# A change to a kernel

A Trainium2 kernel in raw Bass. Each change is traced through the code before it is run; then its result is given, and at the end why.

## The inputs

The reference program's inputs, by name, type and shape:

~~~text
x: float32 [64, 32, 512]
cond_128: float32 [64, 128]
fside_S_0: float32 [32]
L0_cond_W0: float32 [128, 128]
L0_cond_b0: float32 [128]
L0_cond_W1: float32 [128, 128]
L0_cond_b1: float32 [128]
L0_cond_W2: float32 [128, 8]
L0_cond_b2: float32 [8]
L0_cond_weight: float32 [8, 32, 32, 1]
L0_cond_bias_k: float32 [8, 32]
L0_attn_Wq: float32 [512, 512]
L0_attn_Wkv: float32 [512, 32]
L0_attn_Wo: float32 [512, 512]
L0_cond2_weight: float32 [32, 8, 9]
L0_cond2_c_weight: float32 [32, 128]
L0_ffn_W_org: float32 [512, 512]
L0_ffn_lora_down: float32 [8, 512, 64]
L0_ffn_lora_up: float32 [8, 64, 512]
L0_ffn_lora_keys: float32 [8, 128]
L0_ffn_Wq: float32 [128, 512]
~~~

## The kernel

This version passes the check below. Parts that the changes do not touch are left out, as marked.

~~~python
import concourse.bass as bass
from concourse import mybir
from contextlib import ExitStack
F32 = mybir.dt.float32
F32R = mybir.dt.float32r
ALU = mybir.AluOpType
ACT = mybir.ActivationFunctionType
AX = mybir.AxisListType
P = 128
BATCH, SEQ, DIM = 64, 32, 512
TOK = BATCH * SEQ
GROUPS = 8
GT = TOK // GROUPS
GB = GT // SEQ
NQ = GT // P
PH = DIM // P
HEADS, HD = 32, 16
HC = P // HD
PAIRS = GB // 2
EXPERTS, RANK = 8, 64
MIX = 8
HI, LO = 0, 1
# ... lines 23 to 34 left out
def build(nc, x_d, start_d, keep_d, kvc_d, w_d, swap_d, out_d):
    ctx = ExitStack()
    with ctx:
# ... lines 38 to 41 left out
        W = {n: sb(n, [P, 2, PH, DIM], F32R) for n in WEIGHTS}
# ... lines 43 to 46 left out
        o_h = sb("o_h", [P, 2, PH, GT], F32R)
        q_x = sb("q_x", [P, 2, PH * GT], F32R)
        kdiag = sb("kdiag", [P, 2, HC, GT], F32R)
        vdiag = sb("vdiag", [P, 2, GB, 2, 4, HD], F32R)
        probsT = sb("probsT", [P, 2, GB, HC, SEQ], F32R)
        xphase = sb("xphase", [P, 2, GB, P + 2], F32R)
        staging = sb("staging", [P, 3, DIM])
        xin = sb("xin", [P, NQ * DIM])
        x1 = sb("x1", [P, NQ, DIM])
        tmp = sb("tmp", [P, 2, DIM])
        soft = sb("soft", [P, 5, DIM])
        aggb = sb("aggb", [P, TOK])
# ... lines 59 to 69 left out
        coef = sb("coef", [P, 2, EXPERTS // 2, GB])
# ... lines 71 to 73 left out
        hmlp = aggb[:, 0:2 * BATCH].rearrange("p (a b) -> p a b", a=2)
        diag_att = aggb[:, DIM:DIM + BATCH // 4 * MIX]
        start = soft[:, 3:5, :].rearrange("p a b -> p (a b)")
        def st(name):
            a, b = START_AT[name]
            return start[:, a:b]
        def kp(name):
            a, b = KEEP_AT[name]
            return keep[:, a:b]
        def q_half(s, k):
            return q_x[:, s, :].rearrange("p (b c s) -> p b c s", b=GB, c=PH)[:, :, 2 * k:2 * k + 2, :]
        def av_part(half, q):
            return avbank[q][0:64].rearrange("p a (b h s) -> p (a b) h s", b=2, h=HC)[:, :, 4 * half:4 * half + 4]
        def o_part(s, half, q):
            return o_h[64 * half:64 * half + 64, s, :, q * P:(q + 1) * P].rearrange("p h (s b) -> p b h s", b=4)
# ... lines 89 to 92 left out
        ones = kp("ones")
# ... lines 94 to 99 left out
        feat, score, aux = pb("feat", 2), pb("score", 2), pb("aux", 2)
        rows = [pb(f"rows{q}") for q in range(NQ)]
        feat, sc = [feat[:, k, :] for k in range(2)], [score[:, k, :] for k in range(2)]
        row = [r[:, 0, :] for r in rows]
        small = aux[:, 1, :]
        ybank = [aux[:, 0, :], feat[0]]
        ytbank = [feat[1], aux[:, 0, :]]
        avbank = [score, aux]
# ... lines 108 to 113 left out
        zeroed = sem("zeroed")
        w_hi, w_lo, kvc_hi, kvc_lo = sem("w_hi"), sem("w_lo"), sem("kvc_hi"), sem("kvc_lo")
        mlp_mm, mlp_act, mixs_dve, mixs_exp, bank_kept = (sem("mlp_mm"), sem("mlp_act"), sem("mixs_dve"),
                                                          sem("mixs_exp"), sem("bank_kept"))
        ctx_mm, ctx_done = sem("ctx_mm"), sem("ctx_done")
        agg_outer, agg_mm, agg_done = sem("agg_outer"), sem("agg_mm"), sem("agg_done")
# ... lines 120 to 125 left out
        q_mm, q_hi, q_lo = sem("q_mm"), sem("q_hi"), sem("q_lo")
        s_mm, s_bias, s_max, s_sub, s_exp, s_sum, s_rec, s_norm, s_tr, p_hi, p_lo = (
            sem("s_mm"), sem("s_bias"), sem("s_max"), sem("s_sub"), sem("s_exp"), sem("s_sum"),
            sem("s_rec"), sem("s_norm"), sem("s_tr"), sem("p_hi"), sem("p_lo"))
        av_mm, o_hi, o_lo = sem("av_mm"), sem("o_hi"), sem("o_lo")
        wo_mm, x1_add = sem("wo_mm"), sem("x1_add")
        xph_hi, xph_lo = sem("xph_hi"), sem("xph_lo")
        y_mm, y_t, yt_mm, y_sum, y_hi, y_lo = sem("y_mm"), sem("y_t"), sem("yt_mm"), sem("y_sum"), sem("y_hi"), sem("y_lo")
        co_mm, co_dve, co_exp = sem("co_mm"), sem("co_dve"), sem("co_exp")
        h_mm, h_t, h_hi, h_lo = sem("h_mm"), sem("h_t"), sem("h_hi"), sem("h_lo")
# ... lines 136 to 147 left out
        CO = 9
        block = ctx.enter_context(nc.Block())
        @block.sync
        def _(sp):
            sp.dma_start(start[:, 0:START_N], start_d).then_inc(start_in, 16)
            def load_weight(n):
# ... lines 154 to 157 left out
                sp.dma_start(stage(n), w_d[name][:, c * DIM:(c + 1) * DIM]).then_inc(stage_in[n % SLOTS], 16)
            def spread_k(g, heads):
                sp.wait_ge(kv_hi, g + 1)
                sp.wait_ge(kv_lo, g + 1)
                for h in heads:
                    src = 32 * (h % 4)
                    sp.dma_start(kdiag[HD * h:HD * (h + 1), :, h, :].bitcast(F32),
                                 kv_hl[src:src + HD, :, :].bitcast(F32)).then_inc(k_spread, 16)
            def load_x(g):
                sp.dma_start(xin[:].rearrange("p (q c) -> p q c", q=NQ),
# ... lines 168 to 170 left out
            def by_phase(b, g=None):
                for q in range(NQ):
                    sp.wait_ge(x1_add, NQ * b + q + 1)
                    sp.dma_start(swap_rows[q], x1[:, q, :].rearrange("p (t j) -> p t j", t=PH)).then_inc(swap_out[q], 16)
                for q in range(NQ):
# ... lines 176 to 182 stand in the diff
                    sp.dma_start(out_g[:, bass.ds(b, 1), q].squeeze(1), x1[:, q, :]).then_inc(out_done[q], 16)
                for q in range(NQ):
                    sp.wait_ge(out_done[q], 16 * (b + 1))
                    if not last:
# ... lines 187 to 192 left out
            sp.wait_ge(zeroed, 3)
            spread_k(0, range(HC))
# ... lines 195 to 200 left out
            with sp.Fori(1, GROUPS - 1) as g:
                by_phase(g - 1, g)
                sp.wait_ge(xph_hi, NQ * g)
                sp.wait_ge(xph_lo, NQ * g)
                load_x(g + 1)
                store(g - 1, False)
            by_phase(GROUPS - 2, GROUPS - 1)
            store(GROUPS - 2, False)
            by_phase(GROUPS - 1)
            store(GROUPS - 1, True)
        @block.tensor
        def _(pe):
            def split_mm(out, a_hi, a_lo, b_hi, b_lo, first, last):
# ... lines 214 to 220 stand in the diff
            pe.wait_ge(mlp_act, 1)
            pe.matmul(small[:, 0:BATCH], st("w1"), hmlp[:, 0, :], start=True, stop=True).then_inc(mlp_mm, 1)
            pe.wait_ge(mlp_act, 2)
            pe.matmul(small[0:BATCH, 0:MIX], hmlp[:, 1, :], st("w2"), start=True, stop=True).then_inc(mlp_mm, 1)
            pe.wait_ge(mixs_dve, 7)
            pe.matmul(small[:, 0:NB4 * MIX], st("sel")[0:BATCH, :], diag_att[0:BATCH, :],
                      start=True, stop=True).then_inc(mlp_mm, 1)
            def agg_part(c):
                pe.wait_ge(agg_outer, c + 1)
                if c == 0:
                    pe.wait_ge(keep_in, 16)
# ... lines 232 to 238 stand in the diff
                pe.wait_ge(mix_ready, g + 1)
                for k in range(2):
                    for t in range(2 * k, 2 * k + 2):
                        for q in range(NQ):
                            at = (t % 2) * GT + q * P
                            xs = [q_x[:, s, q * DIM + t * P:q * DIM + (t + 1) * P] for s in (HI, LO)]
                            ms = [mixd[:, s, q].rearrange("p a b -> p (a b)") for s in (HI, LO)]
                            mm = split_mm(feat[k][:, at:at + P], xs[HI], xs[LO], ms[HI], ms[LO], True, True)
                    mm.then_inc(c1_mm, 1)
            def kv_and_q(g):
                pe.wait_ge(kvc_hi, 1)
                pe.wait_ge(kvc_lo, 1)
                for t in range(PH):
# ... lines 252 to 255 left out
                    mm = split_mm(small[:, 0:GT], ws[HI], ws[LO], c1_y[:, HI, t, :], c1_y[:, LO, t, :],
# ... lines 257 to 260 left out
                for c in range(PH):
                    for t in range(PH):
                        ws = [W["wq"][:, s, t, c * P:(c + 1) * P] for s in (HI, LO)]
                        at = (c % 2) * GT
                        mm = split_mm(feat[c // 2][:, at:at + GT], ws[HI], ws[LO],
                                      c1_y[:, HI, t, :], c1_y[:, LO, t, :], t == 0, t == PH - 1)
                    if c % 2:
                        mm.then_inc(q_mm, 1)
            def scores(g, p):
                if p == 0:
                    pe.wait_ge(q_hi, 2 * (g + 1))
                    pe.wait_ge(q_lo, 2 * (g + 1))
                    pe.wait_ge(k_spread, 16 * HC * (g + 1))
                if p >= 2:
                    pe.wait_ge(s_bias, PAIRS * g + p - 1)
                for b in (2 * p, 2 * p + 1):
                    qs = [q_x[:, s, b * P:(b + 1) * P] for s in (HI, LO)]
                    ks = [kdiag[:, s, :, b * SEQ:(b + 1) * SEQ] for s in (HI, LO)]
# ... lines 279 to 296 stand in the diff
                for q in range(NQ):
                    pe.wait_ge(o_hi, 2 * (NQ * b + q + 1))
                    pe.wait_ge(o_lo, 2 * (NQ * b + q + 1))
                    for c in range(PH):
                        os = [o_h[:, s, c, q * P:(q + 1) * P] for s in (HI, LO)]
                        mm = split_mm(row[q], os[HI], os[LO], W["wo"][:, HI, c, :], W["wo"][:, LO, c, :],
                                      c == 0, c == PH - 1)
                    mm.then_inc(wo_mm, 1)
            def conv(b, with_front):
                for q in range(NQ):
                    pe.wait_ge(xph_hi, NQ * b + q + 1)
                    pe.wait_ge(xph_lo, NQ * b + q + 1)
                    if q == 1 and with_front:
                        pe.wait_ge(q_hi, 2 * (b + 1) + 1)
                        pe.wait_ge(q_lo, 2 * (b + 1) + 1)
                    for k in range(3):
                        xs = [xphase[:, s, 4 * q:4 * q + 4, k:k + P] for s in (HI, LO)]
# ... lines 314 to 327 stand in the diff
                    mm = pe.matmul(small[:, 0:GB], kp("wq2")[:, t * P:(t + 1) * P], ysum[:, t, :],
                                   start=(t == 0), stop=(t == PH - 1))
                mm.then_inc(co_mm, 1)
            def coef_scores(b):
                pe.wait_ge(co_dve, CO * b + 2)
                pe.matmul(small[:, 64:64 + GB * EXPERTS], ones, co[:, 1, :], start=True, stop=True)\
                  .then_inc(co_mm, 1)
            def lora_down(b, k):
# ... lines 336 to 339 left out
                for e in (2 * k, 2 * k + 1):
                    for t in range(PH):
                        ws = [W["wd"][:, s, t, e * P:(e + 1) * P] for s in (HI, LO)]
                        at = (e % 2) * GT
                        mm = split_mm(feat[k][:, at:at + GT], ws[HI], ws[LO],
                                      c1_y[:, HI, t, :], c1_y[:, LO, t, :], t == 0, t == PH - 1)
                mm.then_inc(h_mm, 1)
            def base(b, q):
                if q == 0:
                    pe.wait_ge(w_hi, 4 * PH)
                    pe.wait_ge(w_lo, 4 * PH)
                pe.wait_ge(y_hi, NQ * b + q + 1)
                pe.wait_ge(y_lo, NQ * b + q + 1)
                for t in range(PH):
                    ys = [c1_y[:, s, t, q * P:(q + 1) * P] for s in (HI, LO)]
                    split_mm(row[q], ys[HI], ys[LO], W["worg"][:, HI, t, :], W["worg"][:, LO, t, :],
                             t == 0, False)
            def lora_up(b):
                pe.wait_ge(w_hi, 5 * PH)
                pe.wait_ge(w_lo, 5 * PH)
                for k in range(2):
                    pe.wait_ge(h_hi, 2 * b + k + 1)
                    pe.wait_ge(h_lo, 2 * b + k + 1)
                    for q in range(NQ):
                        for e in (2 * k, 2 * k + 1):
                            hs = [o_h[:, s, e, q * P:(q + 1) * P] for s in (HI, LO)]
                            mm = split_mm(row[q], hs[HI], hs[LO], W["wu"][:, HI, e, :], W["wu"][:, LO, e, :],
                                          False, e == PH - 1)
# ... lines 368 to 408 stand in the diff
        def _(act):
            def copy(out, in_):
                return act.activation(out, in_, ACT.Copy)
            act.dma_start(xin[:].rearrange("p (q c) -> p q c", q=NQ), x_g[:, 0]).then_inc(x_in, 16)
            act.dma_start(tmp[:, 0, :], kvc_d).then_inc(kvc_in, 16)
            act.dma_start(keep[:], keep_d).then_inc(keep_in, 16)
            def split_weight(n):
                act.wait_ge(stage_in[n % SLOTS], 16 * (n // SLOTS + 1))
                copy(W[WEIGHTS[n // PH]][:, HI, n % PH, :], stage(n)).then_inc(w_hi, 1)
            def x_split(g):
                act.wait_ge(x_in, 16 * (g + 1))
                copy(q_x[:, HI, :], xin[:]).then_inc(x_hi, 1)
            def aggb_copy(c):
                act.wait_ge(agg_mm, c + 1)
                copy(aggb[:, c * DIM:(c + 1) * DIM], sc[c % 2]).then_inc(agg_done, 1)
            def c1_split(g):
                for k in range(2):
                    act.wait_ge(c1_t, 2 * g + k + 1)
                    copy(c1_y[:, HI, 2 * k:2 * k + 2, :].rearrange("p a b -> p (a b)"),
                         tmp[:, k, :]).then_inc(c1_hi, 1)
            def kv_split(g):
                act.wait_ge(kv_t, g + 1)
                copy(kv_hl[:, HI, :], kvt).then_inc(kv_hi, 1)
            def q_split(g, k):
                act.wait_ge(q_mm, 2 * g + k + 1)
                copy(q_half(HI, k), feat[k].rearrange("p (c b s) -> p b c s", c=2, b=GB)).then_inc(q_hi, 1)
            def exp(g, p):
                act.wait_ge(s_sub, PAIRS * g + p + 1)
                act.activation(soft[:, p % 3, :], soft[:, p % 3, :], ACT.Exp).then_inc(s_exp, 1)
            def probs_split(g, p):
                act.wait_ge(s_tr, PAIRS * g + p + 1)
                copy(probsT[:, HI, 2 * p:2 * p + 2].rearrange("p a b c -> p (a b c)"),
                     soft[:, 3 + p % 2, :]).then_inc(p_hi, 1)
            def o_split(b):
                for q in range(NQ):
                    act.wait_ge(av_mm, NQ * b + q + 1)
                    for half in range(2):
                        copy(o_part(HI, half, q), av_part(half, q)).then_inc(o_hi, 1)
            def xph_split(b, q):
                act.wait_ge(xph_in[q], 16 * (b + 1))
                copy(xphase[:, HI, 4 * q:4 * q + 4, 1:P + 1],
                     xin[:, q * DIM:(q + 1) * DIM].rearrange("p (b j) -> p b j", b=4)).then_inc(xph_hi, 1)
            def y_split(b, q):
                act.wait_ge(yt_mm, NQ * b + q + 1)
                copy(y_part(HI, q), yt_view(q)).then_inc(y_hi, 1)
            def coef_exp(b):
# ... lines 455 to 466 stand in the diff
                kv_split(g)
                q_split(g, 0)
                xph_split(b, 0)
# ... lines 470 to 492 stand in the diff
            x_split(0)
            split_weight(2)
            act.wait_ge(mixs_dve, 3)
            act.activation(mixs[0:BATCH, 8:8 + MIX], mixs[0:BATCH, 0:MIX], ACT.Exp).then_inc(mixs_exp, 1)
            for n in range(3, 9):
                split_weight(n)
            aggb_copy(0)
# ... lines 500 to 512 stand in the diff
            x_split(1)
            exp(0, 2)
            probs_split(0, 0)
            exp(0, 3)
            probs_split(0, 1)
            probs_split(0, 2)
            probs_split(0, 3)
# ... lines 520 to 528 stand in the diff
                xph_split(b, q)
# ... lines 530 to 536 stand in the diff
                return pool.tensor_tensor(out, whole, hi.bitcast(F32), ALU.subtract)
            pool.memset(kdiag[:].bitcast(F32).rearrange("p a b c -> p (a b c)"), 0.0).then_inc(zeroed, 1)
            pool.memset(vdiag[:].bitcast(F32).rearrange("p s b z c d -> p (s b z c d)"), 0.0).then_inc(zeroed, 1)
            pool.memset(xphase[:, :, :, 0:P + 2:P + 1].bitcast(F32), 0.0).then_inc(zeroed, 1)
            def split_weight(n):
                pool.wait_ge(w_hi, n + 1)
                pool.wait_ge(w_lo, n)
                w = W[WEIGHTS[n // PH]]
                lo_of(w[:, LO, n % PH, :], stage(n), w[:, HI, n % PH, :]).then_inc(w_lo, 1)
            def x_split(g):
                pool.wait_ge(x_hi, g + 1)
                for q in range(NQ):
                    sl = slice(q * DIM, (q + 1) * DIM)
                    lo_of(q_x[:, LO, sl], xin[:, sl], q_x[:, HI, sl]).then_inc(x_lo, 1)
            def mix_product(g):
                for q in range(NQ):
                    last = pool.tensor_tensor(
# ... lines 554 to 565 left out
            def c1_split(g):
                for k in range(2):
                    pool.wait_ge(c1_hi, 2 * g + k + 1)
                    sl = [c1_y[:, s, 2 * k:2 * k + 2, :].rearrange("p a b -> p (a b)") for s in (HI, LO)]
                    lo_of(sl[LO], tmp[:, k, :], sl[HI]).then_inc(c1_lo, 1)
            def v_spread(g):
                pool.wait_ge(zeroed, 3)
                pool.wait_ge(v_tr, g + 1)
                pool.tensor_tensor(
                    vdiag[:, :, :, 0].rearrange("p s b c d -> p (s b) c d"),
                    vnat.rearrange("p (n e) -> p n e", e=2 * HD)[:, :, HD:2 * HD].unsqueeze(2)
                    .to_broadcast((P, 2 * GB, 4, HD)),
                    kp("quad").unsqueeze(1).unsqueeze(3).to_broadcast((P, 2 * GB, 4, HD)),
                    ALU.mult).then_inc(v_ready, 1)
            def heads(ap):
                return ap.rearrange("p (h k) -> p h k", k=SEQ)
            def s_subtract(g, p):
                pool.wait_ge(s_max, PAIRS * g + p + 1)
                s = heads(soft[:, p % 3, :])
                pool.tensor_tensor(s, s, smx[:, p, :].unsqueeze(2).to_broadcast((P, 2 * HC, SEQ)),
                                   ALU.subtract).then_inc(s_sub, 1)
            def s_normalize(g, p):
                pool.wait_ge(s_rec, PAIRS * g + p + 1)
# ... lines 589 to 624 stand in the diff
            for n in range(12, 16):
                split_weight(n)
            s_subtract(0, 0)
            s_subtract(0, 1)
            s_normalize(0, 0)
            s_subtract(0, 2)
            s_normalize(0, 1)
            s_subtract(0, 3)
            s_normalize(0, 2)
            s_normalize(0, 3)
            x_split(1)
            pool.wait_ge(s_tr, 2)
            mix_product(1).then_inc(mix_prod, 1)
            mix_diag(1)
            for n in range(16, NW):
# ... lines 640 to 646 stand in the diff
                s_normalize(g, 0)
                s_subtract(g, 2)
# ... lines 649 to 667 stand in the diff
            def heads(ap):
                return ap.rearrange("p (h k) -> p h k", k=SEQ)
            def split_weight(n):
                dve.wait_ge(w_hi, n + 1)
                w = W[WEIGHTS[n // PH]]
                dve.tensor_tensor(w[:, LO, n % PH, :], stage(n), w[:, HI, n % PH, :].bitcast(F32), sub)\
                   .then_inc(w_lo, 1)
            dve.wait_ge(start_in, 16)
            dve.tensor_copy(keep_bank[:], st("bank_w")).then_inc(bank_kept, 1)
            dve.wait_ge(ctx_mm, 1)
            dve.tensor_scalar(ctxb[:], sc[0][:, 0:BATCH], st("fside"), None, add).then_inc(ctx_done, 1)
            split_weight(0)
            split_weight(1)
            lg, B = mixs[0:BATCH], BATCH
            dve.wait_ge(mlp_mm, 3)
            dve.tensor_tensor(lg[:, 0:MIX], small[0:B, 0:MIX], st("b2")[0:B, :], add).then_inc(mixs_dve, 1)
# ... lines 684 to 702 left out
            def mix_reduce(g, first):
                dve.wait_ge(mix_prod, g + 1)
                dve.tensor_reduce(mix_a[:].rearrange("p q o -> p (q o)"),
                                  soft[:, 1, :].rearrange("p (n k) -> p n k", k=MIX), AX.X, add)\
                   .then_inc(mix_red, 1)
                dve.wait_ge(mix_red, g + 1)
                if not first:
                    dve.wait_ge(c1_mm, 2 * g)
                dve.tensor_copy(mix_hl[:, HI], mix_a[:]).then_inc(mix_split, 1)
                dve.wait_ge(mix_split, 2 * g + 1)
                dve.tensor_tensor(mix_hl[:, LO], mix_a[:], mix_hl[:, HI].bitcast(F32), sub).then_inc(mix_split, 1)
            dve.wait_ge(bank_kept, 1)
            for q in range(NQ):
                last = dve.tensor_tensor(
# ... lines 717 to 728 left out
            def c1_bias(g, first):
                for k in range(2):
                    if first:
                        dve.wait_ge(agg_done, 1)
                    dve.wait_ge(c1_mm, 2 * g + k + 1)
                    dve.tensor_tensor(tmp[:, k, :].rearrange("p (t n) -> p t n", t=2),
                                      feat[k].rearrange("p (t n) -> p t n", t=2),
                                      aggb[:, bass.ds(g * GT, GT)].unsqueeze(1).to_broadcast((P, 2, GT)), add)\
                       .then_inc(c1_t, 1)
            def kv(g):
                dve.wait_ge(kv_mm, g + 1)
                dve.tensor_scalar(kvt, small[:, 0:GT], kp("kvscale"), None, mult).then_inc(kv_t, 1)
                dve.wait_ge(kv_hi, g + 1)
# ... lines 742 to 752 stand in the diff
                if p == 3:
                    dve.wait_ge(s_tr, n - 2)
                elif not first:
                    dve.wait_ge(s_tr, PAIRS * g)
                s = soft[:, p % 3, :]
                dve.tensor_tensor(s.rearrange("p (b n) -> p b n", b=2), sc[p % 2].rearrange("p (b n) -> p b n", b=2),
                                  kp("alibi").unsqueeze(1).to_broadcast((P, 2, GT)), add).then_inc(s_bias, 1)
                dve.wait_ge(s_bias, n + 1)
                dve.tensor_reduce(smx[:, p, :], heads(s), AX.X, ALU.max).then_inc(s_max, 1)
            def s_total(g, p):
                n = PAIRS * g + p
                dve.wait_ge(s_exp, n + 1)
                dve.tensor_reduce(ssum[:, p, :], heads(soft[:, p % 3, :]), AX.X, add).then_inc(s_sum, 1)
                dve.wait_ge(s_sum, n + 1)
                dve.reciprocal(srec[:, p, :], ssum[:, p, :]).then_inc(s_rec, 1)
            def s_transpose(g, p, first):
                n = PAIRS * g + p
                dve.wait_ge(s_norm, n + 1)
                if not first or p >= 2:
                    dve.wait_ge(p_lo, n - 1)
                dve.transpose(soft[:, 3 + p % 2, :], soft[:, p % 3, :]).then_inc(s_tr, 1)
            def probs_rest(g, p):
# ... lines 775 to 786 stand in the diff
                    dve.wait_ge(wo_mm, NQ * b + q + 1)
                    dve.tensor_tensor(x1[:, q, :], row[q], x1[:, q, :], add).then_inc(x1_add, 1)
            def y_context(b, with_front):
                for q in range(NQ):
                    dve.wait_ge(y_mm, NQ * b + q + 1)
                    if with_front:
                        dve.wait_ge(c1_lo, 2 * (b + 2))
                        dve.wait_ge(v_ready, b + 2)
                    dve.tensor_tensor(
                        tmp[:, q, :].rearrange("p (b j) -> p b j", b=4), ybank[q].rearrange("p (b j) -> p b j", b=4),
                        ctxb[:, bass.ds(b * GB + 4 * q, 4)].unsqueeze(2).to_broadcast((P, 4, P)), add)\
                       .then_inc(y_t, 1)
            def y_rest(b, q):
                dve.wait_ge(yt_mm, NQ * b + q + 1)
                dve.wait_ge(y_hi, NQ * b + q + 1)
                dve.tensor_tensor(y_part(LO, q), yt_view(q), y_part(HI, q).bitcast(F32), sub).then_inc(y_lo, 1)
            def y_total(b):
                for q in range(NQ):
                    dve.tensor_reduce(ysum[:, :, 4 * q:4 * q + 4],
                                      ytbank[q].rearrange("p (b t o) -> p t b o", b=4, t=PH), AX.X, add)\
                       .then_inc(y_sum, 1)
            def coef_1(b):
                dve.wait_ge(co_mm, 2 * b + 1)
                dve.tensor_copy(co[:, 0, 0:GB], small[:, 0:GB]).then_inc(co_dve, 1)
                dve.wait_ge(co_dve, CO * b + 1)
                dve.tensor_tensor(co[:, 1, :].rearrange("p (b e) -> p b e", e=EXPERTS),
                                  co[:, 0, 0:GB].unsqueeze(2).to_broadcast((P, GB, EXPERTS)),
                                  kp("keysT").unsqueeze(1).to_broadcast((P, GB, EXPERTS)), mult)\
                   .then_inc(co_dve, 1)
            def coef_2(b):
                lg = small[:, 64:64 + GB * EXPERTS].rearrange("p (b e) -> p b e", e=EXPERTS)
                ex = co[:, 3, :].rearrange("p (b e) -> p b e", e=EXPERTS)
                dve.wait_ge(co_mm, 2 * b + 2)
                dve.tensor_reduce(comx[:, 0, :], lg, AX.X, ALU.max).then_inc(co_dve, 1)
                dve.wait_ge(co_dve, CO * b + 3)
                dve.tensor_tensor(co[:, 2, :].rearrange("p (b e) -> p b e", e=EXPERTS), lg,
                                  comx[:, 0, :].unsqueeze(2).to_broadcast((P, GB, EXPERTS)), sub)\
                   .then_inc(co_dve, 1)
                return ex
            def coef_3(b):
                ex = co[:, 3, :].rearrange("p (b e) -> p b e", e=EXPERTS)
                dve.wait_ge(co_exp, b + 1)
                dve.tensor_reduce(comx[:, 1, :], ex, AX.X, add).then_inc(co_dve, 1)
                dve.wait_ge(co_dve, CO * b + 5)
                dve.reciprocal(comx[:, 2, :], comx[:, 1, :]).then_inc(co_dve, 1)
                dve.wait_ge(co_dve, CO * b + 6)
                dve.tensor_tensor(ex, ex, comx[:, 2, :].unsqueeze(2).to_broadcast((P, GB, EXPERTS)), mult)\
                   .then_inc(co_dve, 1)
                dve.wait_ge(co_dve, CO * b + 7)
                pairs = co[:, 3, :].rearrange("p (b c e) -> p c b e", c=EXPERTS // 2, e=2)
                dve.tensor_scalar(coef[:, 0], pairs[:, :, :, 0], kp("even"), None, mult).then_inc(co_dve, 1)
# ... lines 838 to 854 stand in the diff
                    dve.wait_ge(xph_in[q], 16 * (b + 1))
                    dve.tensor_tensor(x1[:, q, :], row[q], x1[:, q, :], add).then_inc(out_add, 1)
# ... lines 857 to 863 stand in the diff
            s_biased(0, 2, True)
            s_total(0, 1)
            s_transpose(0, 0, True)
            s_biased(0, 3, True)
            s_total(0, 2)
            s_transpose(0, 1, True)
            probs_rest(0, 0)
            s_total(0, 3)
            s_transpose(0, 2, True)
            probs_rest(0, 1)
            s_transpose(0, 3, True)
            probs_rest(0, 2)
# ... lines 876 to 919 stand in the diff
            y_total(b)
# ... lines 921 to 927 stand in the diff
    import concourse.bacc as bacc
    from concourse.bass_utils import run_bass_kernel_spmd
    a = {k: np.asarray(v) for k, v in inputs.items()}
    f32 = np.float32
    J = DIM // PH
    def by_phase(rows):
        return rows.reshape(J, PH, -1)
    def cols_by_phase(m):
        return m.reshape(m.shape[0], J, PH).transpose(0, 2, 1).reshape(m.shape[0], DIM)
# ... lines 937 to 976 left out
    start = dict(
        sel=sel, qmask=qmask, condT=a["cond_128"].T, w0=a["L0_cond_W0"], w1=a["L0_cond_W1"], w2=a["L0_cond_W2"],
        b0=a["L0_cond_b0"].reshape(P, 1), b1=a["L0_cond_b1"].reshape(P, 1), b2=spread_rows(a["L0_cond_b2"]),
# ... lines 980 to 983 left out
    keep = dict(
# ... lines 985 to 990 left out
        ident=np.eye(P, dtype=f32))
# ... lines 992 to 1007 left out
~~~

## The check

Each version is built for the chip and then run in the instruction-level simulator with its race detector on. The run must end, and the outputs must be finite and agree with the reference within bounds. A version can fail by a data race, a semaphore race, a deadlock, NaN or inf, wrong values, a read of memory that it has not written, or a refusal by the build. The simulator fills memory that was never written with NaN and refuses most reads of bytes that still belong to an earlier tile.

## Change 1, to the kernel above

~~~diff
--- before.py
+++ after.py
@@ -176,7 +176,7 @@
                     sp.wait_ge(swap_out[q], 16 * (b + 1))
                     sp.dma_start(xin[:, q * DIM:(q + 1) * DIM], swap_cols[q]).then_inc(xph_in[q], 16)
                     if g is not None:
-                        spread_k(g, range(3) if q == 0 else range(3, HC))
+                        spread_k(g, range(1) if q == 0 else range(1, HC))
             def store(b, last):
                 for q in range(NQ):
                     sp.wait_ge(out_add, NQ * b + q + 1)
@@ -214,7 +214,6 @@
                 pe.matmul(out, a_hi, b_hi, start=first, stop=False)
                 pe.matmul(out, a_hi, b_lo, start=False, stop=False)
                 return pe.matmul(out, a_lo, b_hi, start=False, stop=last)
-            pe.wait_ge(zeroed, 3)
             pe.wait_ge(start_in, 16)
             pe.matmul(small[:, 0:BATCH], st("w0"), st("condT"), start=True, stop=True).then_inc(mlp_mm, 1)
             pe.matmul(sc[0][:, 0:BATCH], st("cwT"), st("condT"), start=True, stop=True).then_inc(ctx_mm, 1)
@@ -232,7 +231,7 @@
                     pe.wait_ge(ctx_done, 1)
                 if c >= 2:
                     pe.wait_ge(agg_done, c - 1)
-                pe.matmul(sc[c % 2], ones, soft[:, c % 2, :], start=True, stop=True).then_inc(agg_mm, 1)
+                pe.matmul(sc[c % 2], ones, aggb[:, c * DIM:(c + 1) * DIM], start=True, stop=True).then_inc(agg_mm, 1)
             def mix(g):
                 pe.wait_ge(x_hi, g + 1)
                 pe.wait_ge(x_lo, NQ * (g + 1))
@@ -279,18 +278,17 @@
                     at = (b % 2) * GT
                     mm = split_mm(sc[p % 2][:, at:at + GT], qs[HI], qs[LO], ks[HI], ks[LO], True, True)
                 mm.then_inc(s_mm, 1)
-            def attend(b):
+            def attend(b, q):
                 pe.wait_ge(v_ready, b + 1)
-                for q in range(NQ):
-                    pe.wait_ge(p_hi, PAIRS * b + 2 * q + 2)
-                    pe.wait_ge(p_lo, PAIRS * b + 2 * q + 2)
-                    for m in range(4):
-                        n = 4 * q + m
-                        vs = [vdiag[:, s, n].rearrange("p z c d -> p (z c d)") for s in (HI, LO)]
-                        ps = [probsT[:, s, n].rearrange("p a b -> p (a b)") for s in (HI, LO)]
-                        mm = split_mm(avbank[q][:, m // 2, m % 2 * GT:(m % 2 + 1) * GT],
-                                      vs[HI], vs[LO], ps[HI], ps[LO], True, True)
-                    mm.then_inc(av_mm, 1)
+                pe.wait_ge(p_hi, PAIRS * b + 2 * q + 2)
+                pe.wait_ge(p_lo, PAIRS * b + 2 * q + 2)
+                for m in range(4):
+                    n = 4 * q + m
+                    vs = [vdiag[:, s, n].rearrange("p z c d -> p (z c d)") for s in (HI, LO)]
+                    ps = [probsT[:, s, n].rearrange("p a b -> p (a b)") for s in (HI, LO)]
+                    mm = split_mm(avbank[q][:, m // 2, m % 2 * GT:(m % 2 + 1) * GT],
+                                  vs[HI], vs[LO], ps[HI], ps[LO], True, True)
+                mm.then_inc(av_mm, 1)
             def out_proj(b):
                 pe.wait_ge(w_hi, 2 * PH)
                 pe.wait_ge(w_lo, 2 * PH)
@@ -314,14 +312,13 @@
                         mm = split_mm(ybank[q], wconv[:, HI, k, :], wconv[:, LO, k, :], xs[HI], xs[LO],
                                       k == 0, k == 2)
                     mm.then_inc(y_mm, 1)
-            def transpose_y(b, with_front):
-                for q in range(NQ):
-                    pe.wait_ge(y_t, NQ * b + q + 1)
-                    if q == 0 and with_front:
-                        pe.wait_ge(q_lo, 2 * (b + 1) + 2)
-                    for m in range(4):
-                        mm = pe.transpose(ytbank[q][:, m * P:(m + 1) * P], tmp[:, q, m * P:(m + 1) * P], kp("ident"))
-                    mm.then_inc(yt_mm, 1)
+            def transpose_y(b, q, with_front):
+                pe.wait_ge(y_t, NQ * b + q + 1)
+                if q == 0 and with_front:
+                    pe.wait_ge(q_lo, 2 * (b + 1) + 2)
+                for m in range(4):
+                    mm = pe.transpose(ytbank[q][:, m * P:(m + 1) * P], tmp[:, q, m * P:(m + 1) * P], kp("ident"))
+                mm.then_inc(yt_mm, 1)
             def coef_query(b):
                 pe.wait_ge(y_sum, NQ * (b + 1))
                 for t in range(PH):
@@ -368,41 +365,46 @@
                         if k == 1:
                             mm.then_inc(out_mm, 1)
             mix(0)
-            for c in range(4):
+            agg_part(0)
+            kv_and_q(0)
+            for c in range(1, 4):
                 agg_part(c)
-            kv_and_q(0)
+            pe.wait_ge(zeroed, 3)
+            pe.wait_ge(agg_done, 4)
             for p in range(PAIRS):
-                if p == 0:
-                    pe.wait_ge(agg_done, 4)
                 scores(0, p)
             with pe.Fori(1, GROUPS) as g:
-                attend(g - 1)
+                attend(g - 1, 0)
                 mix(g)
+                attend(g - 1, 1)
                 out_proj(g - 1)
                 kv_and_q(g)
                 conv(g - 1, True)
+                transpose_y(g - 1, 0, True)
                 scores(g, 0)
+                transpose_y(g - 1, 1, True)
                 scores(g, 1)
-                transpose_y(g - 1, True)
+                base(g - 1, 0)
                 scores(g, 2)
-                base(g - 1, 0)
                 scores(g, 3)
+                coef_query(g - 1)
                 base(g - 1, 1)
-                coef_query(g - 1)
+                coef_scores(g - 1)
                 lora_down(g - 1, 0)
-                coef_scores(g - 1)
                 lora_down(g - 1, 1)
                 lora_up(g - 1)
             b = GROUPS - 1
-            attend(b)
+            attend(b, 0)
+            attend(b, 1)
             out_proj(b)
             conv(b, False)
-            transpose_y(b, False)
+            transpose_y(b, 0, False)
+            transpose_y(b, 1, False)
             base(b, 0)
+            coef_query(b)
             base(b, 1)
-            coef_query(b)
+            coef_scores(b)
             lora_down(b, 0)
-            coef_scores(b)
             lora_down(b, 1)
             lora_up(b)
         @block.scalar
@@ -455,12 +457,11 @@
                 act.wait_ge(co_dve, CO * b + 4)
                 act.activation(co[:, 3, :], co[:, 2, :], ACT.Exp,
                                scale=1.0 / (SEQ * 128.0 ** 0.5)).then_inc(co_exp, 1)
-            def h_split(b):
-                for k in range(2):
-                    act.wait_ge(h_t, 2 * b + k + 1)
-                    copy(o_h[:, HI, 2 * k:2 * k + 2, :].rearrange("p a b -> p (a b)"),
-                         tmp[:, k, :]).then_inc(h_hi, 1)
-            def front_and_back(g):
+            def h_split(b, k):
+                act.wait_ge(h_t, 2 * b + k + 1)
+                copy(o_h[:, HI, 2 * k:2 * k + 2, :].rearrange("p a b -> p (a b)"),
+                     tmp[:, k, :]).then_inc(h_hi, 1)
+            def front_and_back(g, last):
                 b = g - 1
                 o_split(b)
                 c1_split(g)
@@ -470,23 +471,25 @@
                 q_split(g, 1)
                 xph_split(b, 1)
                 y_split(b, 0)
+                y_split(b, 1)
                 exp(g, 0)
-                y_split(b, 1)
                 exp(g, 1)
                 exp(g, 2)
                 probs_split(g, 0)
                 coef_exp(b)
                 probs_split(g, 1)
                 exp(g, 3)
-                h_split(b)
+                h_split(b, 0)
+                h_split(b, 1)
+                if not last:
+                    x_split(g + 1)
                 probs_split(g, 2)
                 probs_split(g, 3)
+            act.wait_ge(mlp_mm, 1)
+            act.activation(hmlp[:, 0, :], small[:, 0:BATCH], ACT.Gelu, bias=st("b0")).then_inc(mlp_act, 1)
             act.wait_ge(kvc_in, 16)
             copy(wkv[:, HI], kv_in.unsqueeze(2).to_broadcast((P, PH, 4, 2 * HD)))
             copy(wconv[:, HI].rearrange("p a b -> p (a b)"), tmp[:, 0, 128:512]).then_inc(kvc_hi, 1)
-            act.wait_ge(mlp_mm, 1)
-            act.activation(hmlp[:, 0, :], small[:, 0:BATCH], ACT.Gelu, bias=st("b0")).then_inc(mlp_act, 1)
-            split_weight(0)
             act.wait_ge(mlp_mm, 2)
             act.activation(hmlp[:, 1, :], small[:, 0:BATCH], ACT.Gelu, bias=st("b1")).then_inc(mlp_act, 1)
             split_weight(1)
@@ -500,13 +503,13 @@
             c1_split(0)
             for n in range(9, 12):
                 split_weight(n)
+            kv_split(0)
+            q_split(0, 0)
+            q_split(0, 1)
             for c in range(1, 4):
                 aggb_copy(c)
-            kv_split(0)
             for n in range(12, 17):
                 split_weight(n)
-            q_split(0, 0)
-            q_split(0, 1)
             exp(0, 0)
             exp(0, 1)
             act.wait_ge(s_mm, PAIRS)
@@ -520,9 +523,8 @@
             for n in range(17, NW):
                 split_weight(n)
             with act.Fori(1, GROUPS - 1) as g:
-                front_and_back(g)
-                x_split(g + 1)
-            front_and_back(GROUPS - 1)
+                front_and_back(g, False)
+            front_and_back(GROUPS - 1, True)
             b = GROUPS - 1
             o_split(b)
             for q in range(NQ):
@@ -530,7 +532,8 @@
             for q in range(NQ):
                 y_split(b, q)
             coef_exp(b)
-            h_split(b)
+            h_split(b, 0)
+            h_split(b, 1)
         @block.gpsimd
         def _(pool):
             def lo_of(out, whole, hi):
@@ -589,36 +592,23 @@
                 s = heads(soft[:, p % 3, :])
                 pool.tensor_tensor(s, s, srec[:, p, :].unsqueeze(2).to_broadcast((P, 2 * HC, SEQ)),
                                    ALU.mult).then_inc(s_norm, 1)
-            def xph_split(b):
-                for q in range(NQ):
-                    pool.wait_ge(xph_hi, NQ * b + q + 1)
-                    lo_of(xphase[:, LO, 4 * q:4 * q + 4, 1:P + 1],
-                          xin[:, q * DIM:(q + 1) * DIM].rearrange("p (b j) -> p b j", b=4),
-                          xphase[:, HI, 4 * q:4 * q + 4, 1:P + 1]).then_inc(xph_lo, 1)
-            def h_split(b):
-                for k in range(2):
-                    pool.wait_ge(h_hi, 2 * b + k + 1)
-                    sl = [o_h[:, s, 2 * k:2 * k + 2, :].rearrange("p a b -> p (a b)") for s in (HI, LO)]
-                    lo_of(sl[LO], tmp[:, k, :], sl[HI]).then_inc(h_lo, 1)
             pool.wait_ge(kvc_hi, 1)
             lo_of(wkv[:, LO], kv_in.unsqueeze(2).to_broadcast((P, PH, 4, 2 * HD)), wkv[:, HI])
             lo_of(wconv[:, LO].rearrange("p a b -> p (a b)"), tmp[:, 0, 128:512],
                   wconv[:, HI].rearrange("p a b -> p (a b)")).then_inc(kvc_lo, 1)
             x_split(0)
-            for n in range(PH, 8):
-                split_weight(n)
             pool.wait_ge(keep_in, 16)
             mix_diag(0)
             pool.wait_ge(mixs_dve, 10)
             for c in range(4):
-                if c >= 2:
-                    pool.wait_ge(agg_mm, c - 1)
                 pool.tensor_tensor(
-                    soft[:, c % 2, :].rearrange("p (q n) -> p q n", q=4),
+                    aggb[:, c * DIM:(c + 1) * DIM].rearrange("p (q n) -> p q n", q=4),
                     attd[:, 4 * c:4 * c + 4].unsqueeze(2).to_broadcast((P, 4, P)),
                     st("bank_bias").unsqueeze(1).to_broadcast((P, 4, P)), ALU.mult).then_inc(agg_outer, 1)
-                if c == 1:
-                    c1_split(0)
+            split_weight(PH)
+            c1_split(0)
+            for n in range(PH + 1, 8):
+                split_weight(n)
             for n in range(8, 12):
                 split_weight(n)
             v_spread(0)
@@ -640,7 +630,6 @@
                 split_weight(n)
             def body(g, last):
                 c1_split(g)
-                xph_split(g - 1)
                 v_spread(g)
                 s_subtract(g, 0)
                 s_subtract(g, 1)
@@ -649,19 +638,16 @@
                 s_normalize(g, 1)
                 s_subtract(g, 3)
                 s_normalize(g, 2)
-                h_split(g - 1)
-                s_normalize(g, 3)
                 if not last:
                     pool.wait_ge(s_tr, PAIRS * g + 2)
                     mix_product(g + 1).then_inc(mix_prod, 1)
+                s_normalize(g, 3)
+                if not last:
                     x_split(g + 1)
                     mix_diag(g + 1)
             with pool.Fori(1, GROUPS - 1) as g:
                 body(g, False)
             body(GROUPS - 1, True)
-            b = GROUPS - 1
-            xph_split(b)
-            h_split(b)
         @block.vector
         def _(dve):
             add, sub, mult = ALU.add, ALU.subtract, ALU.mult
@@ -742,11 +728,19 @@
                 dve.tensor_tensor(kv_hl[:, LO, :], kvt, kv_hl[:, HI, :].bitcast(F32), sub).then_inc(kv_lo, 1)
                 dve.wait_ge(kv_lo, g + 1)
                 dve.transpose(vnat, kv_hl.bitcast(F32).rearrange("p s n -> p (s n)")).then_inc(v_tr, 1)
-            def q_rest(g):
-                for k in range(2):
-                    dve.wait_ge(q_hi, 2 * g + k + 1)
-                    dve.tensor_tensor(q_half(LO, k), feat[k].rearrange("p (c b s) -> p b c s", c=2, b=GB),
-                                      q_half(HI, k).bitcast(F32), sub).then_inc(q_lo, 1)
+            def q_rest(g, k):
+                dve.wait_ge(q_hi, 2 * g + k + 1)
+                dve.tensor_tensor(q_half(LO, k), feat[k].rearrange("p (c b s) -> p b c s", c=2, b=GB),
+                                  q_half(HI, k).bitcast(F32), sub).then_inc(q_lo, 1)
+            def xph_rest(b, q):
+                dve.wait_ge(xph_hi, NQ * b + q + 1)
+                dve.tensor_tensor(xphase[:, LO, 4 * q:4 * q + 4, 1:P + 1],
+                                  xin[:, q * DIM:(q + 1) * DIM].rearrange("p (b j) -> p b j", b=4),
+                                  xphase[:, HI, 4 * q:4 * q + 4, 1:P + 1].bitcast(F32), sub).then_inc(xph_lo, 1)
+            def h_rest(b, k):
+                dve.wait_ge(h_hi, 2 * b + k + 1)
+                sl = [o_h[:, s, 2 * k:2 * k + 2, :].rearrange("p a b -> p (a b)") for s in (HI, LO)]
+                dve.tensor_tensor(sl[LO], tmp[:, k, :], sl[HI].bitcast(F32), sub).then_inc(h_lo, 1)
             def s_biased(g, p, first):
                 n = PAIRS * g + p
                 dve.wait_ge(s_mm, n + 1)
@@ -775,12 +769,11 @@
                 dve.wait_ge(p_hi, PAIRS * g + p + 1)
                 sl = [probsT[:, s, 2 * p:2 * p + 2].rearrange("p a b c -> p (a b c)") for s in (HI, LO)]
                 dve.tensor_tensor(sl[LO], soft[:, 3 + p % 2, :], sl[HI].bitcast(F32), sub).then_inc(p_lo, 1)
-            def o_rest(b):
-                for q in range(NQ):
-                    dve.wait_ge(o_hi, 2 * (NQ * b + q + 1))
-                    for half in range(2):
-                        dve.tensor_tensor(o_part(LO, half, q), av_part(half, q),
-                                          o_part(HI, half, q).bitcast(F32), sub).then_inc(o_lo, 1)
+            def o_rest(b, q):
+                dve.wait_ge(o_hi, 2 * (NQ * b + q + 1))
+                for half in range(2):
+                    dve.tensor_tensor(o_part(LO, half, q), av_part(half, q),
+                                      o_part(HI, half, q).bitcast(F32), sub).then_inc(o_lo, 1)
             def attn_residual(b):
                 for q in range(NQ):
                     dve.wait_ge(x1_in[q], 16 * (b + 1))
@@ -838,17 +831,16 @@
                 dve.wait_ge(co_dve, CO * b + 8)
                 dve.scalar_tensor_tensor(out=coef[:, 1], in0=pairs[:, :, :, 1], scalar=kp("odd"),
                                          in1=coef[:, 0], op0=mult, op1=add).then_inc(co_dve, 1)
-            def hidden(b):
-                for k in range(2):
-                    dve.wait_ge(h_mm, 2 * b + k + 1)
-                    dve.wait_ge(co_dve, CO * (b + 1))
-                    dve.wait_ge(yt_mm, NQ * b + k + 1)
-                    dve.tensor_tensor(
-                        tmp[:, k, :].rearrange("p (e s b) -> p e s b", s=SEQ, b=4),
-                        feat[k].rearrange("p (e s b) -> p e s b", s=SEQ, b=4),
-                        coef[:, 1, 2 * k:2 * k + 2, :].rearrange("p e (q b) -> p (e q) b", b=4).unsqueeze(2)
-                        .to_broadcast((P, 2 * NQ, SEQ, 4)), mult)\
-                       .then_inc(h_t, 1)
+            def hidden(b, k):
+                dve.wait_ge(h_mm, 2 * b + k + 1)
+                dve.wait_ge(co_dve, CO * (b + 1))
+                dve.wait_ge(yt_mm, NQ * b + k + 1)
+                dve.tensor_tensor(
+                    tmp[:, k, :].rearrange("p (e s b) -> p e s b", s=SEQ, b=4),
+                    feat[k].rearrange("p (e s b) -> p e s b", s=SEQ, b=4),
+                    coef[:, 1, 2 * k:2 * k + 2, :].rearrange("p e (q b) -> p (e q) b", b=4).unsqueeze(2)
+                    .to_broadcast((P, 2 * NQ, SEQ, 4)), mult)\
+                   .then_inc(h_t, 1)
             def out_residual(b):
                 for q in range(NQ):
                     dve.wait_ge(out_mm, NQ * b + q + 1)
@@ -857,7 +849,8 @@
             c1_bias(0, True)
             dve.wait_ge(keep_in, 16)
             kv(0)
-            q_rest(0)
+            q_rest(0, 0)
+            q_rest(0, 1)
             s_biased(0, 0, True)
             s_biased(0, 1, True)
             s_total(0, 0)
@@ -876,44 +869,54 @@
             probs_rest(0, 3)
             mix_reduce(1, False)
             def body(g, last):
-                o_rest(g - 1)
+                b = g - 1
+                o_rest(b, 0)
                 c1_bias(g, False)
-                attn_residual(g - 1)
+                o_rest(b, 1)
+                attn_residual(b)
                 kv(g)
-                q_rest(g)
-                y_context(g - 1, True)
+                for k in range(2):
+                    q_rest(g, k)
+                    xph_rest(b, k)
+                y_context(b, True)
+                y_rest(b, 0)
                 s_biased(g, 0, False)
-                y_rest(g - 1, 0)
+                y_rest(b, 1)
                 s_biased(g, 1, False)
-                y_rest(g - 1, 1)
-                y_total(g - 1)
+                y_total(b)
                 s_total(g, 0)
                 s_biased(g, 2, False)
-                coef_1(g - 1)
+                coef_1(b)
                 s_total(g, 1)
                 s_transpose(g, 0, False)
-                coef_2(g - 1)
                 s_biased(g, 3, False)
+                coef_2(b)
                 s_transpose(g, 1, False)
+                coef_3(b)
                 s_total(g, 2)
-                coef_3(g - 1)
-                hidden(g - 1)
                 probs_rest(g, 0)
+                hidden(b, 0)
                 probs_rest(g, 1)
+                h_rest(b, 0)
+                s_transpose(g, 2, False)
+                hidden(b, 1)
                 s_total(g, 3)
-                s_transpose(g, 2, False)
+                h_rest(b, 1)
+                if not last:
+                    mix_reduce(g + 1, False)
                 s_transpose(g, 3, False)
                 probs_rest(g, 2)
                 probs_rest(g, 3)
-                if not last:
-                    mix_reduce(g + 1, False)
-                out_residual(g - 1)
+                out_residual(b)
             with dve.Fori(1, GROUPS - 1) as g:
                 body(g, False)
             body(GROUPS - 1, True)
             b = GROUPS - 1
-            o_rest(b)
+            o_rest(b, 0)
+            o_rest(b, 1)
             attn_residual(b)
+            xph_rest(b, 0)
+            xph_rest(b, 1)
             y_context(b, False)
             y_rest(b, 0)
             y_rest(b, 1)
@@ -921,7 +924,9 @@
             coef_1(b)
             coef_2(b)
             coef_3(b)
-            hidden(b)
+            for k in range(2):
+                hidden(b, k)
+                h_rest(b, k)
             out_residual(b)
 def kernel(**inputs):
     import numpy as np
~~~

### Trace

1. The diff in order.
- SP: `spread_k` splits 1/7 instead of 3/5 (`kdiag`, `k_spread`).
- PE: `zeroed` wait moves to before `scores(0, p)`; `agg_part` reads `aggb` chunks instead of `soft`; `attend` and `transpose_y` take a `q`; the prologue becomes `agg_part(0)`, `kv_and_q(0)`, `agg_part(1..3)`; loop order changes.
- ACT: `h_split` takes `k`; `y_split(b, 1)` moves up; `x_split(g + 1)` moves into `front_and_back`; the first Gelu goes before the `kvc_in` copies; `split_weight(0)` disappears; `kv_split(0)` and `q_split(0, k)` move up.
- Pool: `xph_split` and `h_split` go; outer products write `aggb`; `split_weight(PH)` and `c1_split(0)` precede weights 5 to 7.
- DVE: gains `xph_rest` and `h_rest`; `q_rest`, `o_rest`, `hidden` are split; the body is reordered.

2. `spread_k`: `range(1)` plus `range(1, HC)` is still h = 0..7, so `k_spread` grows 16 * 8 = 128 per group, and `scores` waits `16 * HC * (g + 1)`. At g = 1 that is 256, at g = 7 it is 1024. The count closes.

3. PE `zeroed` wait: before the loop only `scores(0, p)` reads `kdiag`, and the wait stands in front of it. `vdiag` is covered through `v_ready`, whose Pool producer waits `zeroed`. The first `conv`, which reads `xphase`, comes later on PE than that wait. This closes.

4. `aggb` as operand of the outer product: do the new writes hit live bytes? `hmlp` is `aggb[:, 0:128]` and `diag_att` is `aggb[:, 512:528]`. The Pool loop follows `pool.wait_ge(mixs_dve, 10)`, while the last PE read of `diag_att` follows `mixs_dve` 7 and gives `mlp_mm` 4. The DVE lines that join 7 to 10 are left out; `attd` is computed from that matmul, so the printed naming suggests order without proving it. The ACT overwrite of chunk c waits `agg_mm` c + 1, so it follows the PE read of the same chunk. PE chunk c waits `agg_outer` c + 1.

5. Moved Pool lo splits: `xph_rest` waits `xph_hi` NQ * b + q + 1 and increments `xph_lo` once per q, twice per group as before. `h_rest` waits `h_hi` 2b + k + 1 and increments `h_lo` twice. Operands are SBUF fp32 reads and F32R writes, the form DVE already uses in `y_rest`. SP still waits `xph_lo` NQ * g before loading `xin`. These counts agree.

6. `hidden(b, 0)`, `hidden(b, 1)` on DVE: `tmp` slot k was last read by transposes, guarded by `yt_mm`. `h_rest(b, 0)` waits `h_hi`, which ACT raises after `h_t`. ACT reaches `h_split(b, 0)` after `exp(g, 3)`; that needs `s_sub` for p = 3, whose `s_biased(g, 3)` precedes `hidden` on DVE. No cycle appears there.

7. ACT prologue. Is the removed `split_weight(0)` present anywhere else? The lines from the Gelu onward are all printed or in the diff: `split_weight(1)`, `x_split(0)`, `split_weight(2)`, `range(3, 9)`, `range(9, 12)`, `range(12, 17)`, `range(17, NW)`. None is n = 0. So nothing copies `stage(0)` into `W[WEIGHTS[0]][:, HI, 0, :]`, and `w_hi` rises NW - 1 times in all.

8. Who else could write that slice? DVE still calls `split_weight(0)`, which writes only `w[:, LO, 0, :]` and reads `w[:, HI, 0, :]`. Pool starts at `PH`. SP loads into `stage(n)`. No printed line writes the HI slice.

9. DVE `split_weight(0)`: `dve.wait_ge(w_hi, 0 + 1)`. ACT `split_weight(1)` raises `w_hi` to 1, so the wait passes. ACT can get there: `mlp_mm` 1 and 2 come from PE with `mlp_act` 1 and 2, `kvc_in` from its DMA, `stage_in[1]` from SP. DVE reaches it after `ctx_mm` 1. Then `dve.tensor_tensor(w[:, LO, n % PH, :], stage(n), w[:, HI, n % PH, :].bitcast(F32), sub)` runs with n = 0 and reads [P, 512] of fp32 that nothing has written. The simulator holds NaN there. This is met on every schedule, early in the prologue.

10. The same instruction reads `stage(0)`. ACT's `stage_in[0]` wait for load 0 was in the removed call; the surviving wait is on another slot's semaphore. The Trainium skill's DMA page states that DMAs through one engine are not ordered and only the full completion semaphore shows the data landed. So the read of `stage(0)` also lacks the wait on its own DMA's semaphore.

11. Later counts: Pool `split_weight(NW - 1)` waits `w_hi` NW, but the maximum is NW - 1, so Pool would hang on the last weight, before its loop body. Every n between is off by one: the wait for n is met by ACT's n + 1, late rather than early.

12. Pool order: `split_weight(4)`, `c1_split(0)`, then 5 to 7, while ACT does weights 3 to 8 before its `c1_split(0)`. Can ACT get weight 8 while Pool holds at `c1_hi` 1? That depends on `SLOTS` and the waits inside `load_weight`, left out. If three slots are used, load 8 needs weight 5 drained, and Pool holds that behind `c1_split(0)`: a cycle. The printed lines do not settle it, but this too lies after step 9.

13. Weighing. Steps 2, 3, 5 and 6 close. Step 9 is certain and earliest: DVE's lo split of weight 0 consumes a hi slice without a writer. The hang on `w_hi` follows later. The forecast is a failure, most likely reported as the read of never-written memory, with a race report the nearest alternative.

Verdict before the run: it reads memory that it has not written, or goes out of bounds (chance of passing: 2 in 100).

### Result

The version read memory that it had not written, or went out of bounds.

~~~text
RuntimeError: Attempt to read data for sbuf tensor wq (id: 6) accessed memory that's uninitialized
~~~

## Trying a fix

Steps 7 to 9 found it: the message's `wq` is likely `WEIGHTS[0]`, whose HI slice 0 DVE reads after ACT lost `split_weight(0)`. The repair returns that call between the Gelus, before `split_weight(1)`, which also restores the `stage_in[0]` wait and `w_hi` numbering.

~~~diff
--- before.py
+++ after.py
@@ -491,4 +491,5 @@
             copy(wkv[:, HI], kv_in.unsqueeze(2).to_broadcast((P, PH, 4, 2 * HD)))
             copy(wconv[:, HI].rearrange("p a b -> p (a b)"), tmp[:, 0, 128:512]).then_inc(kvc_hi, 1)
+            split_weight(0)
             act.wait_ge(mlp_mm, 2)
             act.activation(hmlp[:, 1, :], small[:, 0:BATCH], ACT.Gelu, bias=st("b1")).then_inc(mlp_act, 1)
~~~

ACT again writes HI slice 0 before raising `w_hi` to 1, and the total returns to NW, so DVE's read and Pool's last wait are served. The first Gelu stays early. The remaining risk is the cycle of step 12: load 8 must need no weight later than 4 drained while Pool waits in `c1_split(0)`. Pool drains weight 4 first, which would suffice with four slots. `SLOTS` is not printed, so a hidden deadlock remains possible but less likely than a pass. Chance of passing: 85 in 100.

The patched version passed the check.

The run confirms that the missing ACT call was the fault and that no further fault stops this check; the patched version was not run on a chip. It cures the fault, adding no order beyond the deleted call's own. It takes back that deletion alone; the second Gelu again stands behind the load of weight 0. After that Gelu, before `split_weight(1)`, is another place. `WEIGHTS[0]` and the four slots were guesses at left-out lines.

## Why change 1 failed

The rule comes from the simulator: a `tensor_tensor` read of SBUF bytes that were never written is refused. A count on `w_hi` does not say which weight raised it, so only the order of the calls ties a count to a slice.

Before the change ACT copied weight 0 first, so the first increment stood for the slice that DVE's wait meant, and the copy's own wait covered the load.

A chip would be harmed too: by the code the slice would hold whatever SBUF had, and Pool's last wait on that semaphore could not be met (not run).

The trace in hindsight. Step 9 decided it, on the absence found in step 7.

Step 4 is false in "`diag_att` is `aggb[:, 512:528]`": `BATCH // 4 * MIX` is 16 * 8 = 128, so it is `aggb[:, 512:640]`. That does not touch the outcome.

Step 9 is loose in "`mlp_mm` 1 and 2 come from PE with `mlp_act` 1 and 2": the first matmul waits for `start_in` and not for `mlp_act`, and `mlp_mm` 2 needs `mlp_act` 1. ACT still reaches `split_weight(1)`. Step 5 names the wrong model for an all-SBUF split: `y_rest` reads `yt_view(q)` after `yt_mm`, which is likely the transposes' PSUM output (its definition is left out), while `probs_rest` has the SBUF form. Neither changes the forecast.

Step 4 also rested on left-out DVE lines for `mixs_dve` 7 to 10, and step 12 left its cycle open because `SLOTS` is not printed. The patched version keeps both arrangements and passed, which settles them for the simulator.

Step 11's hang was not reported, as the run stopped first. The patched version does not have it: its ACT call waits for load 0 before raising `w_hi`, and `w_hi` reaches NW.

To carry over. When a reorder moves calls that raise a shared counting semaphore, list the indices each engine handles before and after: a dropped index lets the next one's increment satisfy the wait, and the consumer reads a slice nobody wrote.
